# A change to a kernel

A Trainium2 kernel in raw Bass. Each change is traced through the code before it is run; then its result is given, and at the end why.

## The inputs

The reference program's inputs, by name, type and shape:

~~~text
L0_attn_x: float32 [16, 256, 128]
L0_attn_ln_g: float32 [128]
L0_attn_ln_b: float32 [128]
L0_attn_w_qkv: float32 [1024, 128]
L0_attn_w_out: float32 [128, 512]
L0_ffn_router_w: float32 [128, 8]
L0_ffn_router_b: float32 [8]
L0_ffn_sw1: float32 [128, 256]
L0_ffn_sb1: float32 [256]
L0_ffn_sw2: float32 [256, 128]
L0_ffn_sb2: float32 [128]
L0_ffn_rw1: float32 [8, 128, 256]
L0_ffn_rb1: float32 [8, 256]
L0_ffn_rw2: float32 [8, 256, 128]
L0_ffn_rb2: float32 [8, 128]
L1_attn_ln_w: float32 [128]
L1_attn_ln_b: float32 [128]
L1_attn_uv_w: float32 [640, 128]
L1_attn_uv_b: float32 [640]
L1_attn_gamma: float32 [2, 128]
L1_attn_beta: float32 [2, 128]
L1_attn_w: float32 [127]
L1_attn_o_w: float32 [128, 256]
L1_attn_o_b: float32 [128]
L1_ffn_gate_w: float32 [32, 128]
L1_ffn_gate_bias: float32 [32]
L1_ffn_expert_gate: float32 [32, 64, 128]
L1_ffn_expert_up: float32 [32, 64, 128]
L1_ffn_expert_down: float32 [32, 128, 64]
L1_ffn_shared_gate: float32 [128, 128]
L1_ffn_shared_up: float32 [128, 128]
L1_ffn_shared_down: float32 [128, 128]
~~~

## The kernel

This version passes the check below. Parts that the changes do not touch are left out, as marked.

~~~python
from contextlib import ExitStack
import numpy as np
import concourse.bass as bass
from concourse import mybir
F32 = mybir.dt.float32
F32R = mybir.dt.float32r
BF16 = mybir.dt.bfloat16
ALU = mybir.AluOpType
ACT = mybir.ActivationFunctionType
AX_X = mybir.AxisListType.X
P = 128
SEQS, SEQ, D = 16, 256, 128
G = 2
TOK = G * SEQ
TILES = TOK // P
STEPS = SEQS // G
HEADS, DH, WINDOW = 8, 64, 128
PAIRS = HEADS // 2
E0, HID0 = 8, 256
E1, HID1 = 32, 64
CH1 = E1 * HID1 // P
GROUPS = 4
GE = 256
RING = 4
EPS = 1e-5
MASKED = -3.0e38
TAKEN = -3.0e38
PAIR_SWAP = [i ^ 1 for i in range(32)]
C_LN0G, C_LN0B, C_B1, C_UVB, C_GAMMA, C_BETA, C_OB, C_LN1G, C_LN1B = 0, 1, 2, 20, 23, 25, 27, 28, 29
COLS = 30
OVERLAPS = [("qr2", "qa1"), ("qr3", "qa1"), ("kr2", "qs1"), ("kr3", "qs1"),
            ("qr1", "vrow0"), ("kr1", "vrow1"), ("rtmp1", "bs"), ("rtmp1", "orow"),
            ("pw0", "kb"), ("pw1", "kk0"), ("pw1", "kk1"),
            ("at", "sgl0"), ("at", "sgl1"), ("at", "sgl2"), ("at", "zr"), ("at", "ut0"), ("zr", "ut0"),
            ("atc", "uw0"), ("atc", "uw1"), ("atc", "uw2"), ("atc", "y0r"), ("atc", "ut1"), ("y0r", "ut1"),
            ("pt0", "hh0"), ("pt0", "hh1"), ("pt1", "hh2"), ("pt1", "lay"),
            ("pw0", "hid0"), ("pw0", "hid1"), ("pw1", "hid2"), ("pw1", "hid3"),
            ("kb", "hid0"), ("kb", "hid1"), ("kk0", "hid2"), ("kk0", "hid3"),
            ("kk1", "hid2"), ("kk1", "hid3"), ("z1c", "gt0")]
SHARED = {}
for a_, b_ in OVERLAPS:
    SHARED.setdefault(a_, []).append(b_)
    SHARED.setdefault(b_, []).append(a_)
class Line:
    def __init__(self, name, sem, unit, before, per_step):
        self.name, self.sem, self.unit = name, sem, unit
        self.before = before
        self.per_step = per_step
        self.base = 0
        self.count = 0
    def mark(self, instruction):
        instruction.then_inc(self.sem, self.unit)
        self.count += 1
        return (self, self.count)
def dry_counts():
    return {"before": {}, "per_step": {}, "free": {}, "made": {}}
def two_layers(nc, A, out, counts):
    pe, act, dve, pool, sp = nc.tensor, nc.scalar, nc.vector, nc.gpsimd, nc.sync
    ctx = ExitStack()
    with ctx:
        def sb(name, shape, dt=F32):
            return ctx.enter_context(nc.sbuf_tensor(name, shape, dt))
        def line(name, unit=1):
            n = Line(name, ctx.enter_context(nc.semaphore("s_" + name)), unit,
                     counts["before"].get(name, 1), counts["per_step"].get(name, 10))
            lines.append(n)
            return n
        lines = []
        PE, AC, DV, PL = line("pe"), line("act"), line("dve"), line("pool")
        XIN, WSC0, WSC1, OUT = line("x", 16), line("scratch0", 16), line("scratch1", 16), line("out", 16)
        WB = [line(f"wb{n}", 16) for n in range(RING)]
        STAGE = [Line(f"stage{n}", ctx.enter_context(nc.semaphore(f"s_stage{n}")), 16, 0, 0)
# ... lines 73 to 75 left out
        def load(name, shape, src=None, dt=F32):
            t = sb("w_" + name, shape, dt)
            resident[name] = (t, A[name] if src is None else src)
            return t
        xin = sb("xin", [P, TILES, D])
        cols = load("cols", [P, COLS])
        wqk = load("wqk", [P, HEADS * DH])
        wv = load("wv", [P, HEADS * DH])
# ... lines 84 to 92 left out
        vb = load("vb", [P, GE], A["vb"].partition_broadcast(P))
        rope1 = load("rope1", [P, 2, SEQ])
        wo1 = load("wo1", [P, 2, D])
        sd = load("sd", [P, P])
# ... lines 97 to 115 left out
        y0c, y1c = sb("y0c", [P, 2, TOK], F32R), sb("y1c", [P, 2, TOK], F32R)
        z0c, z1c = sb("z0c", [P, TOK]), sb("z1c", [P, TOK])
        lg0 = sb("lg0", [P, TILES, E0])
        mx0 = sb("mx0", [P, TILES])
        pr0 = sb("pr0", [P, TILES, E0])
        sm0 = sb("sm0", [P, TILES])
        gt0, eq0 = (z1c[:, h * SEQ:(h + 1) * SEQ].rearrange("p (t e f) -> p t e f", e=E0, f=E0)
                    for h in range(2))
        rk0 = sb("rk0", [P, TILES * E0])
# ... lines 125 to 131 left out
        kr = sb("kr", [P, PAIRS, TOK])
# ... lines 133 to 160 left out
        ut = [at[:, 3, :, :].rearrange("p h d -> p (h d)"), atc[:, 3, :]]
        qa1, qs1 = qr[:, 2:4, :], kr[:, 2:4, :]
        kb, kk = (pw[:, i, :, :].rearrange("p (g j) k -> p g j k", g=G) for i in range(2))
        vrow = [qk[:, 1, :].rearrange("p (b e) -> p b e", e=GE) for qk in (qr, kr)]
        bs = rtmp[:, 1, :]
        orow = rtmp[:, 1, :].rearrange("p (t d) -> p t d", d=D)
        gu = sb("gu", [P, 2, TOK])
# ... lines 168 to 170 left out
        ps = ctx.enter_context(nc.psum_tensor("ps", [P, 8, 512], F32))
        scratch0 = nc.dram_tensor("scratch0", (E0, TOK), F32).ap()
        scratch1 = nc.dram_tensor("scratch1", (E1, TOK), F32).ap()
        carriers = {e: ctx.enter_context(nc.semaphore(f"s_carrier{n}")) for n, e in enumerate((dve, sp))}
        def carry(eng):
            eng.sem_inc(carriers[eng], 1)
        step = [None]
        seen = {}
        free = {}
        made = {}
        def wait(eng, *marks):
            for ln, c in marks:
                if seen.get((eng, ln), -1 << 30) >= c:
                    continue
                seen[eng, ln] = c
                if step[0] is None:
                    eng.wait_ge(ln.sem, (ln.base + c) * ln.unit)
                else:
                    eng.wait_ge(ln.sem, step[0] * (ln.per_step * ln.unit) + (ln.before + c) * ln.unit)
                    if eng is sp:
                        carry(sp)
        def last_time(table, name):
            if step[0] is None:
                return []
            then = counts[table].get(name, {})
            return [(ln, then[ln.name] - ln.per_step) for ln in lines if ln.name in then]
        def wait_free(eng, *names):
            for n in [x for n in names for x in (n, *SHARED.get(n, ()))]:
                wait(eng, *(free[n] if n in free else last_time("free", n)))
        def wait_made(eng, *names):
            for n in names:
                wait(eng, *(made[n] if n in made else last_time("made", n)))
        def put(eng, instruction):
            return own[eng].mark(instruction)
        def so_far(eng):
            return (own[eng], own[eng].count)
        loaded, arrived = {}, set()
        for n, (name, (t, src)) in enumerate(resident.items()):
            s = ctx.enter_context(nc.semaphore("s_w_" + name))
            (sp, act)[n % 2].dma_start(t[tuple(slice(None) for _ in t.shape)], src).then_inc(s, 16)
            loaded[name] = s
            if n == 1:
                made["x"] = [XIN.mark(sp.dma_start(xin[:, :, :], A["x"][0]))]
        def need(eng, *names):
            for n in names:
                if (eng, n) not in arrived:
                    arrived.add((eng, n))
                    eng.wait_ge(loaded[n], 16)
        m = put(pool, pool.memset(ident[:, :], 0.0))
# ... lines 220 to 234 left out
        BANK = {f"b{i}": ps[:, i, :] for i in range(8)}
        def product(bank, lhs, rhs, start=True, stop=True):
            return pe.matmul(BANK[bank], lhs, rhs, start=start, stop=stop)
        def long_product(bank, high, low, cols_, start=True, stop=True):
            pe.matmul(BANK[bank], high, cols_[:, 0, :], start=start, stop=False)
            pe.matmul(BANK[bank], high, cols_[:, 1, :], start=False, stop=False)
            return pe.matmul(BANK[bank], low, cols_[:, 0, :], start=False, stop=stop)
        def split(parts, whole):
            high, low = parts
            m = put(pool, pool.tensor_copy(high, whole))
            wait(pool, m)
            return put(pool, pool.tensor_tensor(low, whole, high.bitcast(F32), ALU.subtract))
        def spread(ap, dims):
            return bass.AP(tensor=ap.tensor, offset=ap.offset, ap=[list(ap.ap[0])] + [list(d) for d in dims])
        def seqs(ap):
            return ap.rearrange("p (g t) -> p g t", g=G)
        def layer_norm(layer, src, dst, source, target):
# ... lines 252 to 258 left out
            wait(dve, m)
            m = put(dve, dve.tensor_scalar(ve[:, layer, :], mv[:, layer, :, 1], EPS, None, ALU.add))
            wait(pool, m)
            m = put(pool, pool.tensor_tensor(rstd[:, layer, :], ve[:, layer, :], half_power[:, :],
# ... lines 263 to 266 left out
            for t in range(TILES):
                m = put(dve, dve.tensor_scalar(dst[:, t, :], src[:, t, :], mv[:, layer, t, 0:1],
                                               rstd[:, layer, t:t + 1], ALU.subtract, ALU.mult))
            made[target] = [m]
            free.setdefault(source, []).append(m)
        def to_cols(bank, src, source, dst, target, affine=None):
            wait_made(pe, source)
            wait_free(pe, bank)
            for t in range(TILES):
                m = pe.transpose(BANK[bank][:, t * P:(t + 1) * P], src[:, t, :], ident[:, :])
            m = put(pe, m)
            free.setdefault(source, []).append(m)
            wait(act, m)
            wait_free(act, target)
            if affine is None:
                m = put(act, act.activation(dst[:, 0, :], BANK[bank], ACT.Copy))
                wait(dve, m)
                m = put(dve, dve.tensor_tensor(dst[:, 1, :], BANK[bank], dst[:, 0, :].bitcast(F32),
                                               ALU.subtract))
            else:
                need(act, "cols")
                g, b = affine
                m = put(act, act.activation(dst[:, :], BANK[bank], ACT.Identity,
                                            bias=cols[:, b:b + 1], scale=cols[:, g:g + 1]))
            free[bank] = [m]
            made[target] = [m]
        def to_rows(bank, bias):
            wait_made(act, "sum")
            wait_free(act, "lay")
            if bias is None:
                m = put(act, act.activation(lay[:, :], BANK["b7"], ACT.Copy))
            else:
                m = put(act, act.activation(lay[:, :], BANK["b7"], ACT.Identity, bias=bias, scale=1.0))
            free["b7"] = [m]
            yield
# ... lines 302 to 308 left out
        def rank_below_two(gt, eq, rk, value, n):
# ... lines 310 to 314 left out
            m = put(dve, dve.tensor_tensor(eq[:, :, :, :], eq[:, :, :, :],
                                           spread(tri[:, :, :], [(0, TILES), (E0, n), (1, n)]), ALU.mult))
            wait(dve, m)
            m = put(dve, dve.tensor_tensor(gt[:, :, :, :], gt[:, :, :, :], eq[:, :, :, :], ALU.add))
            wait(dve, m)
            m = put(dve, dve.tensor_reduce(rk[:, :], gt[:, :, :, :].rearrange("p t e f -> p (t e) f"),
                                           AX_X, ALU.add))
            wait(dve, m)
            return m
        def route0():
            need(pe, "rw0")
            wait_made(pe, "y0c")
            wait_free(pe, "b7")
# ... lines 328 to 332 left out
            m = put(pe, m)
            need(dve, "rb0", "tri")
            wait(dve, m)
            m = put(dve, dve.tensor_tensor(lg0[:, :, :], BANK["b7"][:, 0:TILES * E0].rearrange(
                "p (t e) -> p t e", e=E0), spread(rb0[:, :], [(0, TILES), (1, E0)]), ALU.add))
            free["b7"] = [m]
            wait(dve, m)
# ... lines 340 to 346 left out
            wait(dve, m)
            m = put(dve, dve.tensor_reduce(sm0[:, :], pr0[:, :, :], AX_X, ALU.add))
            wait(dve, m)
            m = put(dve, dve.reciprocal(mx0[:, :], sm0[:, :]))
            wait(dve, m)
            m = put(dve, dve.tensor_tensor(pr0[:, :, :], pr0[:, :, :],
                                           spread(mx0[:, :], [(1, TILES), (0, E0)]), ALU.mult))
            wait(dve, m)
            yield
# ... lines 356 to 358 left out
            m = put(dve, dve.scalar_tensor_tensor(
                out=wr0[:, :, :].rearrange("p t e -> p (t e)"), in0=rk0[:, :], scalar=2.0,
                in1=pr0[:, :, :].rearrange("p t e -> p (t e)"), op0=ALU.is_lt, op1=ALU.mult))
            yield
            wait(pe, m)
            wait_free(pe, "b7")
            for t in range(TILES):
                m = pe.transpose(BANK["b7"][0:E0, t * P:(t + 1) * P], wr0[:, t, :], ident[:, :])
            m = put(pe, m)
            free["wr0"] = [m]
            wait(act, m)
            wait_free(act, "wt0")
            m = put(act, act.activation(wt0[0:E0, :], BANK["b7"][0:E0, :], ACT.Copy))
            made["wt0"] = [m]
            free["b7"] = [m]
            wait(sp, m)
            wait_free(sp, "scratch0")
            w = WSC0.mark(sp.dma_start(scratch0, wt0[0:E0, :]))
            free["wt0"] = [w]
            wait(sp, w)
            free["scratch0"] = []
            for n in range(E0 // 2):
                wait_free(sp, f"wb{n}")
                src = bass.AP(tensor=scratch0.tensor, offset=2 * n * TOK,
                              ap=[[0, P], [TOK, 2], [1, TOK]])
                m = WB[n].mark(sp.dma_start(wb[:, 2 * n:2 * n + 2, :], src))
                free["scratch0"].append(m)
                made[f"wb{n}"] = [m]
        def project(p, bank):
            s = p % 2
            need(pe, "wqk")
            wait_made(pe, "z0c")
            wait_free(pe, bank)
            m = put(pe, product(bank, wqk[:, p * P:(p + 1) * P], z0c[:, :]))
            if p == PAIRS - 1:
                free["z0c"] = [m]
            wait(act, m)
            wait_free(act, f"qka{s}")
            m = put(act, act.activation(qka[:, s, :], BANK[bank], ACT.Copy))
            free[bank] = [m]
            yield
            wait(dve, m)
            wait_free(dve, f"qks{s}")
            carry(dve)
            sh = put(dve, dve.stream_shuffle(qks[:, s, :], qka[:, s, :], PAIR_SWAP))
            need(dve, "rope0")
            need(pool, "rope0")
            def table(i):
                return spread(rope0[:, i, :], [(0, G), (1, SEQ)])
            wait(pool, sh)
            wait_free(pool, f"kr{p}", f"qr{p}")
            t1 = put(pool, pool.tensor_tensor(seqs(kr[:, p, :]), seqs(qks[:, s, :]), table(1), ALU.mult))
            t2 = put(pool, pool.tensor_tensor(seqs(qr[:, p, :]), seqs(qks[:, s, :]), table(3), ALU.mult))
            wait_free(dve, f"rtmp{s}")
            c1 = put(dve, dve.tensor_tensor(seqs(rtmp[:, s, :]), seqs(qka[:, s, :]), table(0), ALU.mult))
            wait(dve, c1)
            c2 = put(dve, dve.tensor_tensor(seqs(qka[:, s, :]), seqs(qka[:, s, :]), table(2), ALU.mult))
            free[f"qks{s}"] = [t2]
            yield
            wait(dve, c2, t1)
            k_ = put(dve, dve.tensor_tensor(kr[:, p, :], kr[:, p, :], rtmp[:, s, :], ALU.add))
            wait(dve, t2)
            q_ = put(dve, dve.tensor_tensor(qr[:, p, :], qr[:, p, :], qka[:, s, :], ALU.add))
            free[f"rtmp{s}"], free[f"qka{s}"] = [k_], [q_]
            made[f"rope{p}"] = [q_]
        def values(t, bank):
            need(pe, "wv")
            wait_made(pe, "z0c")
            wait_free(pe, bank)
            m = put(pe, product(bank, z0c[:, t * P:(t + 1) * P], wv[:, :]))
            wait(act, m)
            wait_free(act, f"vr{t}")
            m = put(act, act.activation(vr[:, t, :, 0:DH], BANK[bank].rearrange(
                "p (h d) -> p h d", d=DH), ACT.Copy))
            free[bank] = [m]
            made[f"vr{t}"] = [m]
        units = [(g, p) for p in range(PAIRS) for g in range(G)]
        def scores(u):
            g, p = units[u]
            r = u % 2
            wait_free(pe, f"b{2 * r}", f"b{2 * r + 1}")
            for par in range(2):
                pe.matmul(ps[:, 2 * r + par, P:3 * P], short_ident[:, :],
                          mask[:, :, :].rearrange("p q k -> p (q k)"), start=True, stop=False,
                          skip_group_check=True)
            wait_made(pe, f"rope{p}")
            for qt in range(2):
                for par in range(2):
                    rows = slice(64 * par, 64 * par + 64)
                    q0 = g * SEQ + qt * P
                    m = pe.matmul(ps[:, 2 * r + par, qt * SEQ:(qt + 1) * SEQ], qr[rows, p, q0:q0 + P],
                                  kr[rows, p, g * SEQ:(g + 1) * SEQ], start=False, stop=True,
                                  skip_group_check=True)
            m = put(pe, m)
            if g == G - 1:
                free[f"qr{p}"] = free[f"kr{p}"] = [m]
            wait(dve, m)
            wait_free(dve, f"nmax{r}")
            m = put(dve, dve.tensor_reduce(
                nmax[:, r, :], ps[:, 2 * r:2 * r + 2, :].rearrange("p b (q k) -> p (b q) k", k=SEQ),
                AX_X, ALU.max, negate=True))
            wait(act, m)
            wait_free(act, f"pw{r}")
            for j in range(4):
                m = put(act, act.activation(
                    pw[:, r, j, :], ps[:, 2 * r + j // 2, (j % 2) * SEQ:(j % 2 + 1) * SEQ], ACT.Exp,
                    bias=nmax[:, r, j:j + 1], scale=1.0))
            free[f"b{2 * r}"] = free[f"b{2 * r + 1}"] = [m]
            free[f"nmax{r}"] = [m]
            made[f"pw{r}"] = [m]
        def turn(u):
            r = u % 2
            wait_made(pe, f"pw{r}")
            made[f"pt{r}"] = []
            for par in range(2):
                bank = f"b{4 + par}"
                wait_free(pe, bank)
                for j in range(4):
                    qt, kt = j // 2, j % 2
                    m = pe.transpose(BANK[bank][:, j * P:(j + 1) * P],
                                     pw[:, r, 2 * par + qt, kt * P:(kt + 1) * P], ident[:, :])
                m = put(pe, m)
                free[f"pw{r}"] = [m]
                dst = pt[:, r, 4 * par:4 * par + 4, :].rearrange("p a q -> p (a q)")
                eng = act if par or u % 2 else dve
                wait(eng, m)
                wait_free(eng, f"pt{r}")
                if eng is act:
                    m = put(act, act.activation(dst, BANK[bank], ACT.Copy))
                else:
                    m = put(dve, dve.tensor_copy(dst, BANK[bank]))
                free[bank] = [m]
                made[f"pt{r}"].append(m)
        def weigh(u):
            g, p = units[u]
            r = u % 2
            wait_made(pe, f"pt{r}", f"vr{2 * g}", f"vr{2 * g + 1}")
            wait_free(pe, "b6")
            for j in range(4):
                par, qt = j // 2, j % 2
                for kt in range(2):
                    m = pe.matmul(BANK["b6"][:, j * (DH + 1):(j + 1) * (DH + 1)],
                                  pt[:, r, 4 * par + 2 * qt + kt, :],
                                  vr[:, 2 * g + kt, 2 * p + par, :], start=kt == 0, stop=kt == 1)
            m = put(pe, m)
            free[f"pt{r}"] = [m]
            free[f"vr{2 * g}"] = free[f"vr{2 * g + 1}"] = [m]
            o = BANK["b6"][:, 0:4 * (DH + 1)].rearrange("p (j d) -> p j d", d=DH + 1)
            wait(dve, m)
            m = put(dve, dve.reciprocal(rden[:, :], o[:, :, DH]))
            wait(dve, m)
            if u == 0:
                wait_free(dve, "at")
            dst = at[:, 2 * g:2 * g + 2, 2 * p:2 * p + 2, :].rearrange("p q h d -> p h q d")
            m = put(dve, dve.tensor_tensor(
                dst, o[:, :, 0:DH].rearrange("p (h q) d -> p h q d", q=2),
                spread(rden[:, :], [(2, 2), (1, 2), (0, DH)]), ALU.mult))
            free["b6"] = [m]
            made["at"] = [m]
        def attention_cols(c):
            bank = f"b{4 + c % 2}"
            wait_made(pe, "at")
            wait_free(pe, bank)
            for t in range(TILES):
                m = pe.transpose(BANK[bank][:, t * P:(t + 1) * P],
                                 at[:, t, 2 * c:2 * c + 2, :].rearrange("p h d -> p (h d)"), ident[:, :])
            m = put(pe, m)
            free["at"] = [m]
            if c == 0:
                wait_free(act, "atc")
                wait_free(dve, "atc")
            if c % 2:
                wait(act, m)
                m = put(act, act.activation(atc[:, c, :], BANK[bank], ACT.Copy))
            else:
                wait(dve, m)
                m = put(dve, dve.tensor_copy(atc[:, c, :], BANK[bank]))
            free[bank] = [m]
            made[f"atc{c}"] = [m]
        def up0(e):
            for c in range(2):
                i = 2 * e + c
                k = (2 * ((e + 1) % (E0 + 1)) + c) % 4
                bank = f"b{k}"
                wait_made(pe, "y0c", "w1")
                wait_free(pe, bank)
                m = put(pe, long_product(bank, w1[:, 0, e, c * P:(c + 1) * P],
                                         w1[:, 1, e, c * P:(c + 1) * P], y0c))
                if e == E0 - 1:
                    free["y0c"] = [m]
                wait(act, m)
                wait_free(act, f"hid{k}")
                m = put(act, act.activation(hid[:, k, :], BANK[bank], ACT.Gelu,
                                            bias=cols[:, C_B1 + i:C_B1 + i + 1], scale=1.0))
                free[bank] = [m]
                if e < E0:
                    eng = pool if c else dve
                    wait(eng, m)
                    wait_made(eng, f"wb{e // 2}")
                    m = put(eng, eng.tensor_tensor(hid[:, k, :], hid[:, k, :], wb[:, e, :], ALU.mult))
                    if e % 2:
                        free[f"wb{e // 2}"] = [m] if c == 0 else [*free[f"wb{e // 2}"], m]
                made[f"hid{k}"] = [m]
        def down0(e):
            for c in range(2):
                k = (2 * ((e + 1) % (E0 + 1)) + c) % 4
                need(pe, "w2")
                wait_made(pe, f"hid{k}")
                if e == E0 and c == 0:
                    wait_free(pe, "b7")
                m = put(pe, product("b7", w2[:, e, c, :], hid[:, k, :], start=e == E0 and c == 0,
                                    stop=e == E0 - 1 and c == 1))
                free[f"hid{k}"] = [m]
            made["sum"] = [m]
        def layer0(side, late=lambda e: None):
            n = len(units)
            early = [route0(), project(2, "b7"), project(3, "b7")]
            for i in range(n):
                scores(i)
                if i == 0:
                    for t in range(TILES):
                        values(t, f"b{4 + t}")
                if i >= 1:
                    turn(i - 1)
                if i >= 2:
                    weigh(i - 2)
                for gen, at_ in ((1, (1, 1, 2)), (2, (3, 3, 4)), (0, (2, 3, 5, 6))):
                    for _ in range(at_.count(i)):
                        next(early[gen], None)
                if i == n - 1:
                    side()
            for gen in early:
                for _ in gen:
                    pass
            side()
            turn(n - 1)
            weigh(n - 2)
            up0(E0)
            weigh(n - 1)
            up0(0)
            side()
            attention_cols(0)
            attention_cols(1)
            down0(E0)
            attention_cols(2)
            attention_cols(3)
            side()
            up0(1)
            need(pe, "wo0", "b2")
            for c in range(4):
                wait_made(pe, f"atc{c}")
                m = product("b7", wo0[:, c, :], atc[:, c, :], start=False, stop=False)
            free["atc"] = [put(pe, m)]
            wait_made(pe, "wt0")
            free["wt0"].append(put(pe, product("b7", b2[:, :], wt0[:, :], start=False, stop=False)))
            for e in range(E0):
                down0(e)
                if e + 2 < E0:
                    up0(e + 2)
                side()
                late(e)
        def route1():
            need(pe, "gw")
            wait_made(pe, "y1c")
            wait_free(pe, "b7")
            n = TILES * E1
            for t in range(TILES):
                for part in range(2):
                    m = pe.matmul(BANK["b7"][:, t * E1:(t + 1) * E1],
                                  y1c[:, part, t * P:(t + 1) * P].bitcast(F32), gw[:, :],
                                  start=part == 0, stop=part == 1)
            m = put(pe, m)
            wait(act, m)
            m = put(act, act.activation(er1[:, :], BANK["b7"][:, 0:n], ACT.Exp, scale=-1.0))
            free["b7"] = [m]
            yield
            yield
            need(dve, "gb", "tri")
            wait(dve, m)
            m = put(dve, dve.tensor_scalar(er1[:, :], er1[:, :], 1.0, None, ALU.add))
            wait(dve, m)
            m = put(dve, dve.reciprocal(sc1[:, :, :].rearrange("p t e -> p (t e)"), er1[:, :]))
            wait(dve, m)
            m = put(dve, dve.tensor_tensor(ch1[:, :, :], sc1[:, :, :],
                                           spread(gb[:, :], [(0, TILES), (1, E1)]), ALU.add))
            wait(dve, m)
            flat = ch1[:, :, :].rearrange("p t (g e) -> p (t g) e", g=GROUPS)
            carry(dve)
            for i in range(TILES * GROUPS):
                m = put(dve, dve.max(top[:, i, :], flat[:, i, :]))
            wait(dve, m)
            m = put(dve, dve.tensor_tensor(gs1[:, :, :].rearrange("p t g -> p (t g)"),
                                           top[:, :, 0], top[:, :, 1], ALU.add))
            wait(dve, m)
            yield
            rank_below_two(gt1, eq1, rk1, gs1[:, :, :], GROUPS)
            m = put(dve, dve.tensor_scalar(gm1[:, :], rk1[:, :], 2.0, None, ALU.is_lt))
            wait(dve, m)
            mk = mk1[:, :, :].rearrange("p t (g e) -> p (t g) e", g=GROUPS)
            m = put(dve, dve.tensor_tensor(mk, flat, spread(gm1[:, :], [(1, TILES * GROUPS),
                                                                        (0, E1 // GROUPS)]), ALU.mult))
            wait(dve, m)
            m = put(dve, dve.tensor_scalar(mk1[:, :, :], mk1[:, :, :], 0.0, None, ALU.add))
            wait(dve, m)
            yield
# ... lines 664 to 672 left out
            wait(dve, m)
            m = put(dve, dve.tensor_tensor(mr1[:, :, :], mr1[:, :, :], sc1[:, :, :], ALU.mult))
            wait(dve, m)
            m = put(dve, dve.tensor_reduce(sm1[:, :], mr1[:, :, :], AX_X, ALU.add))
            wait(dve, m)
            m = put(dve, dve.tensor_scalar(sm1[:, :], sm1[:, :], 1e-20, None, ALU.add))
            wait(dve, m)
            m = put(dve, dve.reciprocal(sm1[:, :], sm1[:, :]))
            wait(dve, m)
            wait_free(dve, "wr1")
            m = put(dve, dve.scalar_tensor_tensor(
                out=wr1[:, :, :], in0=mr1[:, :, :], scalar=2.5,
                in1=spread(sm1[:, :], [(1, TILES), (0, E1)]), op0=ALU.mult, op1=ALU.mult))
            yield
            yield
            wait(pe, m)
            wait_free(pe, "b6")
            for t in range(TILES):
                m = pe.transpose(BANK["b6"][0:E1, t * P:(t + 1) * P], wr1[:, t, :], ident[:, :])
            m = put(pe, m)
            free["wr1"] = [m]
            wait(act, m)
            wait_free(act, "wt1")
            m = put(act, act.activation(wt1[:, :], BANK["b6"][0:E1, :], ACT.Copy))
            free["b6"] = [m]
            wait(sp, m)
            wait_free(sp, "scratch1")
            free["scratch1"] = []
            w = WSC1.mark(sp.dma_start(scratch1, wt1[:, :]))
            free["wt1"] = [w]
            made["scratch1"] = [w]
        def spread_weights(n):
            k = n % RING
            wait_made(sp, "scratch1")
            wait_free(sp, f"wb{k}")
            for par in range(2):
                src = bass.AP(tensor=scratch1.tensor, offset=(4 * n + par) * TOK,
                              ap=[[0, 64], [2 * TOK, 2], [1, TOK]])
                m = WB[k].mark(sp.dma_start(wb[64 * par:64 * par + 64, 2 * k:2 * k + 2, :], src))
            free["scratch1"].append(m)
            made[f"wb{k}"] = [m]
        def gated_unit():
            need(pe, "uvw")
            need(act, "cols")
            wait_made(pe, "z1c")
            for c, dst in ((2, bs[:, :]), (0, ut[0]), (1, ut[1])):
                bank = f"b{(4, 5, 6)[c]}"
                wait_free(pe, bank)
                m = put(pe, product(bank, uvw[:, c * P:(c + 1) * P], z1c[:, :]))
                wait(act, m)
                wait_free(act, "bs" if c == 2 else f"ut{c}")
                m = put(act, act.activation(dst, BANK[bank], ACT.Silu,
                                            bias=cols[:, C_UVB + c:C_UVB + c + 1], scale=1.0))
                free[bank] = [m]
                if c == 2:
                    bs_ready = m
                    yield
            u_ready = m
            yield
            need(dve, "cols", "rope1")
            need(pool, "rope1")
            def table(i):
                return spread(rope1[:, i, :], [(0, G), (1, SEQ)])
            wait(dve, bs_ready)
            wait_free(dve, "qa1", "qs1")
            for i in range(2):
                m = put(dve, dve.tensor_scalar(qa1[:, i, :], bs[:, :], cols[:, C_GAMMA + i:C_GAMMA + i + 1],
                                               cols[:, C_BETA + i:C_BETA + i + 1], ALU.mult, ALU.add))
            free["bs"] = [m]
            wait(dve, m)
            turned = []
            for i in range(2):
                carry(dve)
                m = put(dve, dve.stream_shuffle(qs1[:, i, :], qa1[:, i, :], PAIR_SWAP))
                wait(pool, m)
                turned.append(put(pool, pool.tensor_tensor(seqs(qs1[:, i, :]), seqs(qs1[:, i, :]),
                                                           table(1), ALU.mult)))
            yield
            for h in range(2):
                bank = f"b{4 + h}"
                wait_free(pe, bank)
                for t in range(2):
                    tt = 2 * h + t
                    m = pe.matmul(BANK[bank][:, t * GE:(t + 1) * GE], z1c[:, tt * P:(tt + 1) * P],
                                  uvw[:, 3 * P:5 * P], start=True, stop=True)
                m = put(pe, m)
                need(dve, "vb")
                wait(dve, m)
                wait_free(dve, f"vrow{h}")
                v = vrow[h][:, :, :]
                m = put(dve, dve.tensor_tensor(v, BANK[bank].rearrange("p (t e) -> p t e", e=GE),
                                               spread(vb[:, :], [(0, 2), (1, GE)]), ALU.add))
                free[bank] = [m]
                wait(act, m)
                v_ready = put(act, act.activation(v, v, ACT.Silu))
            free["z1c"] = [so_far(pe)]
            yield
            for i in range(2):
                m = put(dve, dve.tensor_tensor(seqs(qa1[:, i, :]), seqs(qa1[:, i, :]), table(0), ALU.mult))
            wait(dve, m)
            for i in range(2):
                wait(dve, turned[i])
                m = put(dve, dve.tensor_tensor(qa1[:, i, :], qa1[:, i, :], qs1[:, i, :], ALU.add))
            free["qs1"] = [m]
            yield
            wait(pe, m)
            need(dve, "relb")
            kk_ready = []
            r = relb[:, :, :]
            flipped = bass.AP(tensor=r.tensor, offset=r.offset + SEQ - 1,
                              ap=[list(r.ap[0]), [SEQ, 2], [-1, SEQ]])
            for g in range(G):
                bank = f"b{4 + g}"
                wait_free(pe, bank)
                for jb in range(2):
                    j0 = g * SEQ + jb * P
                    m = pe.matmul(BANK[bank][:, jb * SEQ:(jb + 1) * SEQ], qa1[:, 1, j0:j0 + P],
                                  qa1[:, 0, g * SEQ:(g + 1) * SEQ], start=True, stop=True)
                m = put(pe, m)
                free["qa1"] = [m]
                wait(dve, m)
                wait_free(dve, "kb")
                m = put(dve, dve.scalar_tensor_tensor(
                    out=kb[:, g, :, :], in0=BANK[bank].rearrange("p (j i) -> p j i", i=SEQ),
                    scalar=float(D) ** -0.5, in1=flipped, op0=ALU.mult, op1=ALU.add))
                free[bank] = [m]
                wait(dve, m)
                wait_free(dve, f"kk{g}")
                kk_ready.append(put(dve, dve.scalar_tensor_tensor(
                    out=kk[:, g, :, :], in0=kb[:, g, :, :], scalar=0.0, in1=kb[:, g, :, :],
                    op0=ALU.max, op1=ALU.mult)))
            free["kb"] = [kk_ready[1]]
            yield
            for g in range(G):
                bank = f"b{4 + g}"
                wait(pe, kk_ready[g], v_ready)
                wait_free(pe, bank)
                for ec in range(2):
                    for jb in range(2):
                        m = pe.matmul(BANK[bank][:, ec * SEQ:(ec + 1) * SEQ],
                                      vrow[g][:, jb, ec * P:(ec + 1) * P], kk[:, g, jb, :],
                                      start=jb == 0, stop=jb == 1)
                m = put(pe, m)
                free[f"kk{g}"] = free[f"vrow{g}"] = [m]
                wait(dve, m, u_ready)
                wait_free(dve, "gu")
                for ec in range(2):
                    m = put(dve, dve.tensor_tensor(
                        gu[:, ec, g * SEQ:(g + 1) * SEQ], BANK[bank][:, ec * SEQ:(ec + 1) * SEQ],
                        ut[ec][:, g * SEQ:(g + 1) * SEQ], ALU.mult))
                free[bank] = [m]
            free["ut0"] = free["ut1"] = made["gu"] = [m]
        def up1(c):
            r = (c + 1) % 3
            bg, bu = f"b{2 * ((c + 1) % 2)}", f"b{2 * ((c + 1) % 2) + 1}"
            wait_made(pe, "y1c", "sgu", "eg", "eu")
            wg, wu = [[sgu[:, part, n, :] if c < 0 else w[:, part, c, :] for part in range(2)]
                      for n, w in enumerate((eg, eu))]
            wait_free(pe, bg)
            m = put(pe, long_product(bg, *wg, y1c))
            wait(act, m)
            wait_free(act, f"sgl{r}")
            s = put(act, act.activation(sgl[:, r, :], BANK[bg], ACT.Silu))
            free[bg] = [s]
            wait_free(pe, bu)
            m = put(pe, long_product(bu, *wu, y1c))
            if c == CH1 - 1:
                free["y1c"] = [m]
            wait(dve, m)
            if c < 0:
                wait(dve, s)
                wait_free(dve, f"hh{r}")
                m = put(dve, dve.tensor_tensor(hh[:, r, :], BANK[bu], sgl[:, r, :], ALU.mult))
                free[bu], free[f"sgl{r}"] = [m], [m]
            else:
                k = c // 2 % RING
                wait_made(dve, f"wb{k}")
                wait_free(dve, f"uw{r}")
                m = put(dve, dve.tensor_tensor(uw[:, r, :], BANK[bu], wb[:, c % (2 * RING), :], ALU.mult))
                free[bu] = [m]
                if c % 2:
                    free[f"wb{k}"] = [m]
                    if c // 2 + RING < CH1 // 2:
                        spread_weights(c // 2 + RING)
                wait(pool, m, s)
                wait_free(pool, f"hh{r}")
                m = put(pool, pool.tensor_tensor(hh[:, r, :], uw[:, r, :], sgl[:, r, :], ALU.mult))
                free[f"uw{r}"] = free[f"sgl{r}"] = [m]
            made[f"hh{r}"] = [m]
        def down1(c):
            r = (c + 1) % 3
            need(pe, "ed", "sd")
            wait_made(pe, f"hh{r}")
            w = sd[:, :] if c < 0 else ed[:, c, :]
            if c < 0:
                wait_free(pe, "b7")
            m = put(pe, product("b7", w, hh[:, r, :], start=c < 0, stop=c == CH1 - 1))
            free[f"hh{r}"] = [m]
            made["sum"] = [m]
        def experts1(side, first_side=lambda: None):
            up1(-1)
            first_side()
            up1(0)
            down1(-1)
            need(pe, "wo1")
            wait_made(pe, "gu")
            for ec in range(2):
                m = product("b7", wo1[:, ec, :], gu[:, ec, :], start=False, stop=False)
            free["gu"] = [put(pe, m)]
            up1(1)
            for c in range(CH1):
                down1(c)
                if c + 2 < CH1:
                    up1(c + 2)
                side()
        def split_layer1():
            pieces = [("sgu", A["sgu"], [sgu[:, part, :, :] for part in range(2)])]
            for name, w in (("eg", eg), ("eu", eu)):
                pieces += [(name, A[name][:, c:c + 4, :], [w[:, part, c:c + 4, :] for part in range(2)])
                           for c in range(0, CH1, 4)]
            def staged(n):
                return gu[:, n % 2, :].rearrange("p (c k) -> p c k", k=P)[:, 0:pieces[n][1].shape[1], :]
            def fetch(n):
                wait_free(sp, f"staged{n % 2}")
                made[f"staged{n % 2}"] = [STAGE[n % 2].mark(sp.dma_start(staged(n), pieces[n][1]))]
            for n in range(2):
                fetch(n)
            for n, (name, _, parts) in enumerate(pieces):
                yield
                wait_made(pool, f"staged{n % 2}")
                m = split(parts, staged(n))
                free[f"staged{n % 2}"] = free["gu"] = made[name] = [m]
                if n + 2 < len(pieces):
                    fetch(n + 2)
        def end_layer0(next_index):
            yield from to_rows("b5", None)
            wait_made(dve, "sum rows", "x")
            wait_free(dve, "x1")
            m = put(dve, dve.tensor_tensor(x1[:, :, :], xin[:, :, :],
                                           BANK["b5"].rearrange("p (t d) -> p t d", d=D), ALU.add))
            free["b5"] = made["x1"] = [m]
            free.pop("x1", None)
            wait(sp, m)
            made["x"] = [XIN.mark(sp.dma_start(xin[:, :, :], A["x"][next_index]))]
            free.pop("x", None)
        def norm1():
            yield from layer_norm(1, x1, y1r, "x1", "y1r")
            yield
            yield from layer_norm(1, y1r, zr, "y1r", "zr")
            yield
            to_cols("b6", zr, "zr", z1c, "z1c", (C_LN1G, C_LN1B))
        def norm0():
            yield from layer_norm(0, xin, y0r, "x", "y0r")
            yield
            yield from layer_norm(0, y0r, zr, "y0r", "zr")
            to_cols("b6", y0r, "y0r", y0c, "y0c")
            yield
            to_cols("b5", zr, "zr", z0c, "z0c", (C_LN0G, C_LN0B))
        def end_layer1_input():
            to_cols("b5", y1r, "y1r", y1c, "y1c")
        def shortcut():
            wait_made(pool, "y1r")
            wait_free(pool, "x1s")
            m = put(pool, pool.tensor_tensor(x1s[:, :, :], x1[:, :, :], y1r[:, :, :], ALU.add))
            made["x1s"] = [m]
            free["y1r"].append(m)
            free["x1"].append(m)
        def end_layer1(index):
            yield from to_rows("b4", cols[:, C_OB:C_OB + 1])
            wait_made(dve, "sum rows", "x1s")
            wait_free(dve, "orow")
            m = put(dve, dve.tensor_tensor(orow[:, :, :], x1s[:, :, :],
                                           BANK["b4"].rearrange("p (t d) -> p t d", d=D), ALU.add))
            free["b4"] = free["x1s"] = [m]
            wait(sp, m)
            free["orow"] = [OUT.mark(sp.dma_start(out[index], orow[:, :, :]))]
        def run_all(*steps):
            for gen in steps:
                for _ in gen:
                    pass
        def abreast(first, lead, second):
            for n in range(1 << 10):
                a = next(first, "done")
                b = next(second, "done") if n >= lead else None
                if a == b == "done":
                    return
                yield
        def steps_of(*steps):
            for gen in steps:
                yield from gen
        wait(pe, pool_ready)
        wait(dve, pool_ready)
        run_all(norm0(), project(0, "b5"), project(1, "b6"))
        need(pool, "w1")
        m = split([w1[:, part, :, :] for part in range(2)], w1_whole)
        made["w1"] = free["wb0"] = free["wb1"] = free["wb2"] = [m]
# ... lines 969 to 974 left out
        before = {ln.name: ln.count for ln in lines}
# ... lines 976 to 982 left out
        def all_wait(total):
            for eng in (pe, act, dve, pool, sp):
                for ln in lines:
                    eng.wait_ge(ln.sem, total(ln) * ln.unit)
            seen.clear()
            free.clear()
            made.clear()
# ... lines 990 to 992 left out
        with nc.Fori(1, STEPS) as register:
# ... lines 994 to 998 left out
            next(finish0)
            side = steps_of(abreast(norm1(), 1, norm0()), abreast(gated_unit(), 1, project(0, "b6")),
                            project(1, "b5"))
            experts1(lambda: next(side, None), lambda: run_all(finish0))
            finish1 = end_layer1(register - 1)
            next(finish1)
            run_all(side)
            end_layer1_input()
            run_all(finish1)
# ... lines 1008 to 1010 left out
        def table(marks_of):
            return {n: {ln.name: max(c for l2, c in marks if l2 is ln) for ln, _ in marks}
                    for n, marks in marks_of.items()}
# ... lines 1014 to 1024 left out
def shape_constants():
# ... lines 1026 to 1042 left out
    ang = (freq[:, None] * tok.astype(f4)[None, :]).astype(f4).astype(np.float64)
    rope1 = np.zeros((P, 2, SEQ), f4)
    rope1[:, 0] = np.repeat(np.cos(ang), 2, axis=0)
    s = np.repeat(np.sin(ang), 2, axis=0)
    s[0::2] *= -1.0
    rope1[:, 1] = s
    tri = np.tril(np.ones((E0, E0), f4), -1)
    return {"rope0": rope0, "rope1": rope1, "tri": tri}
def lay_out(i):
    def t(a):
        return np.asarray(a)
# ... lines 1054 to 1059 left out
    b1 = np.concatenate([t(i["L0_ffn_rb1"]), t(i["L0_ffn_sb1"])[None]]).reshape(2 * (E0 + 1), P)
    cols = np.stack([t(i["L0_attn_ln_g"]), t(i["L0_attn_ln_b"]), *b1,
                     uvb[0:P], uvb[P:2 * P], pair(uvb[2 * GE:]),
                     pair(t(i["L1_attn_gamma"])[0]), pair(t(i["L1_attn_gamma"])[1]),
# ... lines 1064 to 1068 left out
    return {
        "x": rows(i["L0_attn_x"]),
        "cols": cols,
        "wqk": wqk,
        "wv": wqkv[HEADS * DH:].T,
# ... lines 1074 to 1093 left out
def kernel(**inputs):
# ... lines 1095 to 1097 left out
    def build(counts):
        nc = bacc.Bacc("TRN2", target_bir_lowering=False, num_devices=1)
        A = {n: nc.dram_tensor("in_" + n, a.shape, mybir.dt.from_np(a.dtype), kind="ExternalInput").ap()
             for n, a in arrays.items()}
        out = nc.dram_tensor("out", (STEPS, P, TILES, D), F32, kind="ExternalOutput").ap()
        return nc, two_layers(nc, A, out, counts)
# ... lines 1104 to 1110 left out
~~~

## The check

Each version is built for the chip and then run in the instruction-level simulator with its race detector on. The run must end, and the outputs must be finite and agree with the reference within bounds. A version can fail by a data race, a semaphore race, a deadlock, NaN or inf, wrong values, a read of memory that it has not written, or a refusal by the build. The simulator fills memory that was never written with NaN and refuses most reads of bytes that still belong to an earlier tile.

## Change 1, to the kernel above

~~~diff
--- before.py
+++ after.py
@@ -409,6 +409,7 @@
             wait_free(pool, f"kr{p}", f"qr{p}")
             t1 = put(pool, pool.tensor_tensor(seqs(kr[:, p, :]), seqs(qks[:, s, :]), table(1), ALU.mult))
             t2 = put(pool, pool.tensor_tensor(seqs(qr[:, p, :]), seqs(qks[:, s, :]), table(3), ALU.mult))
+            yield
             wait_free(dve, f"rtmp{s}")
             c1 = put(dve, dve.tensor_tensor(seqs(rtmp[:, s, :]), seqs(qka[:, s, :]), table(0), ALU.mult))
             wait(dve, c1)
@@ -582,6 +583,8 @@
                     turn(i - 1)
                 if i >= 2:
                     weigh(i - 2)
+                if i >= 4 and i % 2 == 0:
+                    attention_cols(i // 2 - 2)
                 for gen, at_ in ((1, (1, 1, 2)), (2, (3, 3, 4)), (0, (2, 3, 5, 6))):
                     for _ in range(at_.count(i)):
                         next(early[gen], None)
@@ -597,10 +600,8 @@
             weigh(n - 1)
             up0(0)
             side()
-            attention_cols(0)
-            attention_cols(1)
+            attention_cols(2)
             down0(E0)
-            attention_cols(2)
             attention_cols(3)
             side()
             up0(1)
@@ -726,28 +727,32 @@
                 free[bank] = [m]
                 if c == 2:
                     bs_ready = m
-                    yield
+                yield
             u_ready = m
-            yield
-            need(dve, "cols", "rope1")
+            need(dve, "rope1")
             need(pool, "rope1")
             def table(i):
                 return spread(rope1[:, i, :], [(0, G), (1, SEQ)])
-            wait(dve, bs_ready)
-            wait_free(dve, "qa1", "qs1")
+            wait(act, bs_ready)
+            wait_free(act, "qa1")
+            affine = []
             for i in range(2):
-                m = put(dve, dve.tensor_scalar(qa1[:, i, :], bs[:, :], cols[:, C_GAMMA + i:C_GAMMA + i + 1],
-                                               cols[:, C_BETA + i:C_BETA + i + 1], ALU.mult, ALU.add))
-            free["bs"] = [m]
-            wait(dve, m)
+                affine.append(put(act, act.activation(
+                    qa1[:, i, :], bs[:, :], ACT.Identity, bias=cols[:, C_BETA + i:C_BETA + i + 1],
+                    scale=cols[:, C_GAMMA + i:C_GAMMA + i + 1])))
+            free["bs"] = [affine[1]]
+            yield
             turned = []
             for i in range(2):
+                wait(dve, affine[i])
+                if i == 0:
+                    wait_free(dve, "qs1")
                 carry(dve)
                 m = put(dve, dve.stream_shuffle(qs1[:, i, :], qa1[:, i, :], PAIR_SWAP))
                 wait(pool, m)
                 turned.append(put(pool, pool.tensor_tensor(seqs(qs1[:, i, :]), seqs(qs1[:, i, :]),
                                                            table(1), ALU.mult)))
-            yield
+                yield
             for h in range(2):
                 bank = f"b{4 + h}"
                 wait_free(pe, bank)
@@ -765,16 +770,16 @@
                 free[bank] = [m]
                 wait(act, m)
                 v_ready = put(act, act.activation(v, v, ACT.Silu))
-            free["z1c"] = [so_far(pe)]
-            yield
+                if h == 1:
+                    free["z1c"] = [so_far(pe)]
+                yield
             for i in range(2):
                 m = put(dve, dve.tensor_tensor(seqs(qa1[:, i, :]), seqs(qa1[:, i, :]), table(0), ALU.mult))
-            wait(dve, m)
-            for i in range(2):
-                wait(dve, turned[i])
+                wait(dve, m, turned[i])
                 m = put(dve, dve.tensor_tensor(qa1[:, i, :], qa1[:, i, :], qs1[:, i, :], ALU.add))
-            free["qs1"] = [m]
-            yield
+                if i == 1:
+                    free["qs1"] = [m]
+                yield
             wait(pe, m)
             need(dve, "relb")
             kk_ready = []
@@ -801,8 +806,9 @@
                 kk_ready.append(put(dve, dve.scalar_tensor_tensor(
                     out=kk[:, g, :, :], in0=kb[:, g, :, :], scalar=0.0, in1=kb[:, g, :, :],
                     op0=ALU.max, op1=ALU.mult)))
-            free["kb"] = [kk_ready[1]]
-            yield
+                if g == 1:
+                    free["kb"] = [kk_ready[1]]
+                yield
             for g in range(G):
                 bank = f"b{4 + g}"
                 wait(pe, kk_ready[g], v_ready)
@@ -821,6 +827,8 @@
                         gu[:, ec, g * SEQ:(g + 1) * SEQ], BANK[bank][:, ec * SEQ:(ec + 1) * SEQ],
                         ut[ec][:, g * SEQ:(g + 1) * SEQ], ALU.mult))
                 free[bank] = [m]
+                if g == 0:
+                    yield
             free["ut0"] = free["ut1"] = made["gu"] = [m]
         def up1(c):
             r = (c + 1) % 3
@@ -881,6 +889,7 @@
             free["gu"] = [put(pe, m)]
             up1(1)
             for c in range(CH1):
+                side()
                 down1(c)
                 if c + 2 < CH1:
                     up1(c + 2)
~~~

### Trace

1. The diff, hunk by hunk.
   - `project`: a third `yield`, after `t2` and before `c1`. Touches qks, kr, qr, rtmp, qka and every caller that counts its steps.
   - `layer0` loop: `attention_cols(0)` at i=4 and `attention_cols(1)` at i=6. Banks b4 and b5, buffers at and atc.
   - `layer0` tail: only columns 2 and 3 remain there.
   - `gated_unit`, first hunk: the affine into qa1 moves from DVE to ACT, and yields shift. Touches bs, qa1, qs1.
   - `gated_unit`, later hunks: yields inside the loops; `free["z1c"]`, `free["qs1"]` and `free["kb"]` set on the last trip; the qa1 multiply and add are fused per i.
   - `experts1`: a second `side()` per c.

2. `attention_cols` at i=4. `units` lists g fastest, so units 0 and 1 are pair 0, 2 and 3 are pair 1, 4 and 5 are pair 2, 6 and 7 are pair 3. At i=4 `weigh(0)`, `weigh(1)` and `weigh(2)` have been emitted. Column 0 reads `at[:, t, 0:2, :]`, which is pair 0 in all four tiles, written by units 0 and 1. `wait_made(pe, "at")` holds the mark of `weigh(2)`, a later DVE count, so it covers both. At i=6 `weigh(4)` is out and column 1 needs units 2 and 3. Columns 2 and 3 come after `weigh(n - 1)`. The data are there.

3. Could b4 collide with `turn`? `turn(3)` sets `free["b4"]` to its evacuation mark, `attention_cols(0)` does `wait_free(pe, bank)`, and then stores its own copy's mark, which `turn(4)` waits for. Bank b5 with column 1 follows the same chain. Both engines wait on atc and its sharers at c == 0. `weigh(3)` later writes other heads of at, so the transposes of column 0 are not overwritten. Closed by `wait_free(pe, bank)`.

4. The new `yield` in `project`. Before the change the body had two yields: after the copy into qka, and after `free[f"qks{s}"] = [t2]`. Three `next` calls therefore ended it. Now there are three yields, and the fourth `next` runs the tail:
   `k_ = put(dve, ... kr + rtmp ...)`, `q_ = put(dve, ... qr + qka ...)`, `made[f"rope{p}"] = [q_]`.
   The schedule in `layer0` is unchanged: `((1, (1, 1, 2)), (2, (3, 3, 4)), (0, (2, 3, 5, 6)))`.

5. By hand for `early[1] = project(2, "b7")`.
   - i=1, first next: matmul, copy to qka0, stops.
   - i=1, second next: shuffle, pool `t1` into kr2, pool `t2` into qr2, stops at the new yield.
   - i=2, third next: `c1`, `c2`, stops at the last yield.
   - i=3 to 7: no further entry for generator 1.

   The tail is emitted only by `for gen in early: for _ in gen`, after the loop. For `project(3)`: i=3 twice, i=4 once, and likewise no fourth call.

6. Who needs the tail? At i=4 `scores(4)` has p=2 and executes `wait_made(pe, "rope2")`; at i=6 `scores(6)` needs `rope3`. Neither name has been set on this pass. `wait_made` then takes `last_time("made", n)`. With `step[0]` None that is `[]`, so there is no wait at all. Inside the Fori body it is the previous trip's mark, already met when this trip's pool writes begin. Either way PE goes on to read `qr[rows, 2, ...]` and `kr[rows, 2, ...]` with nothing from this trip awaited.

7. Is there an indirect order from pool `t1` and `t2` to PE? A chain needs some engine to wait for a pool mark from `t2` on and then be awaited by PE before `scores(4)`. The waits on t1 and t2 are `wait(dve, c2, t1)` and `wait(dve, t2)`, both in the unemitted tail. `free["qks0"] = [t2]` is consumed by the next project with s=0, but `project(3)` has s=1 and waits for qks1, whose mark comes from `project(1)`, earlier on the pool queue. `turn`, `weigh` and `scores` wait for PE, ACT and DVE marks. `side()` is first called at i=7. The printed lines of `route0` have no pool wait; lines 328 to 332, 340 to 346 and 356 to 358 are left out and cannot be read. No printed chain exists. The Trainium skill's overview says that engines run in parallel and synchronise only through semaphores, so the pool's writes of kr2 and qr2 and PE's reads of them are unordered.

8. Does the late DVE add race with `scores` too? DVE's `tensor_reduce` waits for each score's PE mark, and the adds sit behind the one of `scores(7)` on DVE's queue, so they come after the reads. That closes the DVE pair as a race, but makes the values wrong: the scores of pairs 2 and 3 use only the shuffled product, without `rtmp` and `qka`. Where the pool is behind (its queue can hold a large w1 split in the prologue), PE could even see unwritten or old bytes. Those are consequences of the same missing wait.

9. ACT affine in `gated_unit`. `need(act, "cols")` is already at the head. `wait(act, bs_ready)` and `wait_free(act, "qa1")` cover bs, and qr2 and qr3 through SHARED. Scale and bias are `[P, 1]` SBUF operands, which ACTIVATE takes. The shuffles do `wait(dve, affine[i])` before qa1 is read or changed. Dropping `need(dve, "cols")` leaves no printed DVE read of cols there.
   One side effect: `free["qr2"]` names PE's scores, not the late `q_`; that would matter only if no other wait covers `q_`.

10. Fused qa1 loop: `wait(dve, m, turned[i])` precedes each add, and PE waits for the last m, which covers the earlier count. kb, z1c and qs1 get their free marks on the last trip, with marks that cover both trips. `side()` uses `next(side, None)`, and `run_all(side)` drains what is left, so extra calls are harmless.

11. Weighing. The moved columns and the ACT affine hold. The fault is the `yield` in `project` without a fourth entry in the schedule: `scores(4)` and `scores(6)` lose their wait for `rope2` and `rope3`. The missing order is present on every schedule, from the first pass on. Wrong values would follow, but the race on kr and qr between pool writes and PE reads should be met first. The forecast is a data race.

Verdict before the run: it fails with a data race (chance of passing: 3 in 100).

### Result

The version failed with a data race.

~~~text
RaceCondition: Single-core race (core 0)
READ(kr) without proper synchronization with prior op WRITE(kr) which is Pool instruction #23, but this READ is only synchronized with Pool instructions through #20.
Prior Instruction I-257 :  PL TensorTensor wait:S[s_dve]>=41 out=[dt.float32@kr_set+1024:[[2048, 128], [1, 512]]] in=[dt.float32@qks_set:[[1024, 128], [1, 512]], dt.float32@w_rope0_set+256:[[1024, 128], [0, 2], [1, 256]]] op=AluOpType.mult  update:S[s_pool]++1
Current Instruction I-382 :  PE Matmult out=[dt.float32@ps_set:[[4096, 128], [1, 256]]] in=[dt.float32@kr_set+1024:[[2048, 64], [1, 256]], dt.float32@qr_set+1024:[[2048, 64], [1, 128]]] start_tensor_calc=False stop_tensor_calc=True tile_size=(64, 128) tile_position=(0, 0) 
~~~

## Trying a fix

Steps 4 to 7 found this. I-257 is the Pool `t1`, #23, writing kr at +1024, which is kr2; I-382 is the PE read in `scores(4)`, synchronised only through #20. Generators 1 and 2 each need a fourth entry, before `scores(4)` and `scores(6)`.

~~~diff
--- before.py
+++ after.py
@@ -586,5 +586,5 @@
                 if i >= 4 and i % 2 == 0:
                     attention_cols(i // 2 - 2)
-                for gen, at_ in ((1, (1, 1, 2)), (2, (3, 3, 4)), (0, (2, 3, 5, 6))):
+                for gen, at_ in ((1, (1, 1, 2, 3)), (2, (3, 3, 4, 5)), (0, (2, 3, 5, 6))):
                     for _ in range(at_.count(i)):
                         next(early[gen], None)
~~~

The fourth entries set `made["rope2"]` at i=3 and `made["rope3"]` at i=5, so PE waits for `q_`, behind DVE's waits for `t1` and `t2`. The other `project` calls are drained by `run_all`. Buffers 0 and 1 stay apart, and the tail touches no bank. The remaining risk is a fault that the race hid, in the finer yields of `gated_unit`, the earlier columns, or the left-out drivers of `side`. Chance of passing: 87 in 100.

The patched version passed the check.

The run confirms that the fourth entries cure the race: the patched version passed, though it was not run on a chip. Every hunk of the change stays, the new `yield` included. The wait that PE regains is the dependency of the scores on the finished `kr` and `qr`; on DVE's queue the adds again stand before the reductions of those scores. Each tail now comes one unit later, at i=3 and i=5. The other printed callers of `project` drain it, so none needs mending. No hunk was tested alone.

## Why change 1 failed

The Trainium skill's overview gives the deciding rule: engines order only through semaphores. Before the change the third `next` issued `q_`, behind DVE's waits for the two Pool products, and PE waited for `q_`. A chip would be harmed too (not run): the adds into `kr` and `qr` come after the scores' reads, so those scores lack the `rtmp` and `qka` terms even if Pool finishes early.

The trace in hindsight. The forecast was right. Steps 5 and 6 decided it. Two sentences of step 7 are false, though its conclusion stands. The printed lines of `route0` do have a Pool wait: `wait_free(sp, f"wb{n}")` meets the mark of the `w1` split, which the prologue stores in `free["wb0"]` to `free["wb2"]`. On later trips `weigh(0)` also waits for Pool marks, because `wait_free(dve, "at")` takes in `sgl0` to `sgl2`. All these marks come before `t1` on the Pool queue, so they order nothing here. Step 7 rested partly on left-out lines of `route0` and said so; the message settles that doubt. The wrong values of step 8 follow from the same missing tail, and the patched version removes them with it. Its unwritten or old bytes remain a possibility that no run shows. The side effect noted in step 9, a late `q_` not named by `free["qr2"]`, also goes: `scores` now waits for `q_` before its mark is stored.

To carry over. When a yield is added to a generator driven by a fixed schedule, recount the `next` calls of every caller, and check that each mark is set before its consumer's code is issued. Here an absent name quietly becomes no wait or last trip's wait.
